# A change to a kernel

A Trainium2 kernel in Tile. Each change is traced through the code before it is run; then its result is given, and at the end why.

## The kernel

This version passes the check below.

~~~python
from contextlib import ExitStack
import numpy as np
import concourse.bass as bass
import concourse.tile as tile
from concourse import mybir
from concourse.masks import make_identity
from concourse._compat import with_exitstack
F32 = mybir.dt.float32
AF = mybir.ActivationFunctionType
ALU = mybir.AluOpType
AX = mybir.AxisListType
P = 128
S = 56
C = 128
WS = 7
SS = 3
SE = S + SS
NH = 4
HD = C // NH
WT = WS * WS
NWR = S // WS
RT = WS * S
NT = S * S
NM = 32
FF = 512
NF = FF // P
TC = 2 * S
NCH = NT // TC
NG = NT // (8 * S)
GT = 8 * S
NL = 4 * S
JP = 64
HB = 512
HALVES = (slice(0, P // 2), slice(P // 2, P))
SQRT_S = float(np.sqrt(float(S)))
QS = HD ** (-0.5)
FF_GROUPS = (HB, HB, HB, HB, HB, 320, 256)
FF_AT = (8, 9, 10, 12, 13, 14, 15)
PW = JP + WT
CONV_BEGIN = NWR + 3
@with_exitstack
def swin_fourier_kernel(
    ctx: ExitStack,
    tc: tile.TileContext,
    x: bass.AP,
    rpb_rev: bass.AP,
    w_qkv_t: bass.AP,
    w_proj_t: bass.AP,
    b_proj: bass.AP,
    w0: bass.AP,
    w1: bass.AP,
    W1: bass.AP,
    b1: bass.AP,
    W2: bass.AP,
    b2: bass.AP,
    shift_mask: bass.AP,
    group_avg: bass.AP,
    dct: bass.AP,
    idct_w: bass.AP,
    idct_h: bass.AP,
    out: bass.AP,
):
    nc = tc.nc
    NB = x.shape[0]
    const = ctx.enter_context(tc.tile_pool(name="const", bufs=1))
    big = ctx.enter_context(tc.tile_pool(name="big", bufs=1))
    work = ctx.enter_context(tc.tile_pool(name="work", bufs=2))
    small = ctx.enter_context(tc.tile_pool(name="small", bufs=2))
    psum = ctx.enter_context(tc.tile_pool(name="psum", bufs=2, space=bass.MemoryType.PSUM))
    dram = ctx.enter_context(tc.tile_pool(name="dram", bufs=2, space=bass.MemoryType.DRAM))
    def bank(tag, bufs):
        return psum.tile([P, HB], F32, tag=tag, name=tag, bufs=bufs)
    def attn_bank():
        return bank("pa", 4)
    def conv_bank():
        return bank("pc", 4)
    def chunks_of(t, b, n0, n1):
        tok = t[b].rearrange("h w c -> (h w) c")
        wrap = (S - SS) // 2
        if n0 < wrap:
            e = min(n1, wrap)
            part = tok[SS * S + n0 * TC : SS * S + e * TC].rearrange("(n p) c -> p n c", p=TC)
            yield n0, e, slice(0, TC), part
        if n0 <= wrap < n1:
            yield wrap, wrap + 1, slice(0, S), t[b, S - 1].unsqueeze(1)
            yield wrap, wrap + 1, slice(S, TC), t[b, 0].unsqueeze(1)
        if n1 > wrap + 1:
            a = max(n0, wrap + 1)
            t0 = (2 * a + SS) % S * S
            part = tok[t0 : t0 + (n1 - a) * TC].rearrange("(n p) c -> p n c", p=TC)
            yield a, n1, slice(0, TC), part
    def halved(dst, lhsT, rhs, start=True, stop=True):
        for p in range(0, dst.shape[0], P // 2):
            ps = slice(p, min(p + P // 2, dst.shape[0]))
            nc.tensor.matmul(dst[ps], lhsT=lhsT[:, ps], rhs=rhs, start=start, stop=stop)
    def load_part(t, b, k):
        h = NCH // 2
        for a, e, p, src in chunks_of(x, b, k * h, (k + 1) * h):
            nc.sync.dma_start(t[p, a:e], src)
    def load_image(b, parts=2):
        t = big.tile([TC, NCH, C], F32, tag="xl", name="xl", bufs=2)
        for k in range(parts):
            load_part(t, b, k)
        return t
    xls = {0: load_image(0)}
    FIRST = ("gavg", "wqkv", "bproj")
    def const_load(shape, src, name):
        t = const.tile(shape, F32, tag=name, name=name)
        (nc.scalar if name in FIRST else nc.sync).dma_start(t, src)
        return t
    ident = const.tile([P, P], F32, tag="ident", name="ident")
    make_identity(nc, ident)
    ident_x = const.tile([TC, 2, SE], F32, tag="ident_x", name="ident_x")
    for r in range(2):
        nc.vector.tensor_copy(ident_x[:, r, :S], ident[:TC, r * S : (r + 1) * S])
        nc.vector.tensor_copy(ident_x[:, r, S:], ident[:TC, r * S : r * S + SS])
    gavg = const_load([P, P], group_avg, "gavg")
    wqkv = const_load([P, 3 * C], w_qkv_t, "wqkv")
    wproj = const_load([P, C], w_proj_t, "wproj")
    bproj = const_load([TC, C], b_proj.partition_broadcast(TC), "bproj")
    rpb = work.tile([P, 4, C], F32, tag="zT", name="rpb").rearrange("p n c -> p (n c)")
    rpb = rpb[:, : NH * WT].rearrange("p (h y x) -> p h y x", h=NH, y=WS)
    nc.vector.memset(rpb, 0.0)
    span = 2 * WS - 1
    with nc.allow_non_contiguous_dma(reason="relative position bias, once"):
        cols = work.tile([P, 4, C], F32, tag="zT", name="rpb_cols").rearrange("p n c -> p (n c)")
        cols = cols[:WS, : NH * span * WS].rearrange("p (h y x) -> p h y x", h=NH, y=span)
        for ix in range(WS):
            src = bass.AP(
                rpb_rev.tensor, rpb_rev.offset + WS - 1 - ix, [[span, NH * span], [1, WS]]
            )
            (nc.scalar if ix % 2 else nc.sync).dma_start(
                cols[ix : ix + 1].rearrange("p h y x -> p (h y) x"), src.unsqueeze(0)
            )
        for iy in range(WS):
            nc.sync.dma_start(
                rpb[iy * WS : (iy + 1) * WS], cols[:, :, WS - 1 - iy : span - iy]
            )
    nc.sync.dma_start(rpb[JP : JP + WT], rpb[0:WT])
    mask_sb = work.tile([P, 4, C], F32, tag="sq", name="mask", bufs=1).rearrange("p n c -> p (n c)")
    mask_sb = mask_sb[:, : 4 * WT].rearrange("p (r k j) -> p r k j", r=2, k=2)
    nc.vector.memset(mask_sb, 0.0)
    for hh in range(2):
        rows = slice(hh * JP, hh * JP + WT)
        for k, src in enumerate((shift_mask[:, 0, 0:WT], shift_mask[:, 2, JP : JP + WT])):
            nc.sync.dma_start(mask_sb[rows, :, k], src.rearrange("r p j -> p r j"))
    NP = NWR // 2
    bm = const.tile([P, 2, 2, NP, 2, WT], F32, tag="bm", name="bm")
    nc.gpsimd.memset(bm, 0.0)
    rpb_f = rpb.rearrange("p (t u) y x -> p t u (y x)", u=2)
    def bias_and_mask(r):
        for t in range(2):
            for half in range(2):
                rows = slice(half * JP, half * JP + WT)
                for k, p0, p1 in ((0, 0, NP - half), (1, NP - half, NP)):
                    for p in range(p0, p1):
                        nc.vector.tensor_tensor(
                            bm[rows, r, t, p],
                            rpb_f[rows, t],
                            mask_sb[rows, r, k].unsqueeze(1).to_broadcast([WT, 2, WT]),
                            ALU.add,
                        )
    bias_and_mask(0)
    dct_w = const_load([TC, 2 * NM], dct, "dct_w")
    dct_h = const.tile([TC, 2 * NM], F32, tag="dct_h", name="dct_h")
    for r in range(0, TC, S):
        nc.sync.dma_start(dct_h[r : r + S - SS], dct[r + SS : r + S])
        nc.sync.dma_start(dct_h[r + S - SS : r + S], dct[r : r + SS])
    idctw = const.tile([P, 2 * S], F32, tag="idctw", name="idctw")
    idcth = const.tile([P, S, 2], F32, tag="idcth", name="idcth")
    with nc.allow_non_contiguous_dma(reason="constant, once"):
        for blk in range(8):
            li = blk // 4
            ls = slice(blk * NM // 2, (blk + 1) * NM // 2)
            modes = slice(blk // 2 * NM + blk % 2, (blk // 2 + 1) * NM, 2)
            nc.sync.dma_start(idctw[ls], idct_w[modes, li * 2 * S : (li + 1) * 2 * S])
            src = idct_h.rearrange("p (h r) -> p h r", r=4)[modes, :, 2 * li : 2 * li + 2]
            nc.sync.dma_start(idcth[ls, : S - SS], src[:, SS:])
            nc.sync.dma_start(idcth[ls, S - SS :], src[:, :SS])
    idcth = idcth.rearrange("p h r -> p (h r)")
    if NB > 1:
        xls[1] = load_image(1)
    w1sb = const_load([P, NM, C], w1, "w1sb")
    w0sb = const_load([P, NM, C], w0, "w0sb")
    wff1 = const_load([P, FF], W1, "wff1")
    b1sb = const_load([P, NF], b1.rearrange("(f p) -> p f", p=P), "b1sb")
    wff2 = const_load([P, NF, C], W2.rearrange("(f p) o -> p f o", p=P), "wff2")
    b2sb = const_load([P, C], b2.partition_broadcast(P), "b2sb")
    mhalf = const.tile([P, 1], F32, tag="mhalf", name="mhalf")
    nc.gpsimd.memset(mhalf, -0.5)
    gmean = const.tile([TC, P], F32, tag="gmean", name="gmean")
    nc.gpsimd.memset(gmean, 1.0 / (4 * NT))
    k_sb = big.tile([P, 2, NWR, WT], F32, tag="k", name="k")
    heads = const.tile([P, 2], F32, tag="heads", name="heads")
    nc.vector.memset(heads, 0.0)
    for h in range(NH):
        nc.vector.memset(heads[h * HD : (h + 1) * HD, h % 2 : h % 2 + 1], 1.0)
    q_sb = big.tile([P, RT + JP - WT], F32, tag="q", name="q")
    nc.gpsimd.memset(q_sb, 0.0)
    v_sb, a_sb = [], []
    for i in range(3):
        v_sb.append(big.tile([P, NWR // 2, C], F32, tag=f"v{i}", name=f"v{i}"))
        a_sb.append(big.tile([P, NH, NP, JP], F32, tag=f"a{i}", name=f"a{i}"))
        nc.gpsimd.memset(a_sb[i], 0.0)
    class Image:
        pass
    def image_begin(b):
        im = Image()
        im.b = b
        im.half = b not in xls
        im.x = load_image(b, 1) if im.half else xls.pop(b)
        im.xw, im.aT = {}, {}
        im.st = small.tile([P, NWR, 6], F32, tag="st0", name="st0", bufs=2)
        im.part = small.tile([TC, 2, C // 4, NWR], F32, tag="part", name="part", bufs=1)
        im.scr = dram.tile([S, S, C], F32, tag="scr", name="scr", bufs=2)
        return im
    def image_groups(im, i):
        pt = [attn_bank(), attn_bank()]
        pts = [
            p[:, : n * S].rearrange("p (j r s) -> p j r s", r=n, s=WS) for p, n in zip(pt, (8, 6))
        ]
        for c in range(7):
            nc.tensor.transpose(
                pts[c // 4][:, :, 2 * (c % 4) : 2 * (c % 4) + 2],
                im.x[:, WS * i // 2 + c],
                ident_x[:, :, SS:].rearrange("p r (j s) -> p j r s", s=WS),
            )
        for k in range(2):
            im.xw[i + k] = big.tile([P, RT + JP - WT], F32, tag="xw", name="xw", bufs=10)
            nc.gpsimd.memset(im.xw[i + k][:, RT:], 0.0)
            xw = im.xw[i + k][:, :RT]
            dst = xw.rearrange("p (j r s) -> p j r s", r=WS, s=WS)
            if k:
                nc.scalar.copy(dst[:, :, 0], pts[0][:, :, WS])
                nc.scalar.copy(
                    dst[:, :, 1:].rearrange("p j r s -> p j (r s)"),
                    pts[1].rearrange("p j r s -> p j (r s)"),
                )
            else:
                nc.scalar.copy(
                    dst.rearrange("p j r s -> p j (r s)"),
                    pts[0][:, :, :WS].rearrange("p j r s -> p j (r s)"),
                )
            nc.vector.bn_stats(im.st[:, i + k], xw)
        if im.b:
            image_bias(im, i)
    def image_bias(im, i):
        n0, n1 = WS * i // 2, WS * (i + 2) // 2
        for a, e in ((n0, n0 + 4), (n0 + 4, n1)):
            piece = im.x[:, a:e]
            nc.gpsimd.tensor_tensor(
                piece, piece, bproj.unsqueeze(1).to_broadcast([TC, e - a, C]), ALU.add
            )
    stat = const.tile([P, C // 4], F32, tag="stat", name="stat")
    nc.vector.memset(stat, 0.0)
    def image_norm(im):
        GR = C // 16
        def average(out, src):
            sums = small.tile([P, GR], F32, tag="gsums", name="gsums", bufs=2)
            nc.vector.tensor_reduce(
                sums, src.rearrange("p (g c) -> p g c", c=4), axis=AX.X, op=ALU.add
            )
            nc.vector.tensor_scalar(
                out.rearrange("p (g c) -> p g c", c=4),
                sums.unsqueeze(2).to_broadcast([P, GR, 4]),
                0.25,
                None,
                ALU.mult,
            )
        yield
        nc.vector.bn_aggr(stat[:, 0:2], im.st)
        turned = small.tile([P, 32], F32, tag="turned", name="turned", bufs=2)
        nc.vector.transpose(turned, stat)
        mean = small.tile([P, 2, 32], F32, tag="gmeans", name="gmeans", bufs=2)
        average(mean[:, 0], turned)
        nc.vector.tensor_tensor(turned, turned, mean[:, 0], ALU.subtract)
        nc.vector.tensor_tensor(turned, turned, turned, ALU.mult)
        average(mean[:, 1], turned)
        back = small.tile([P, 2, 32], F32, tag="back", name="back", bufs=2)
        nc.vector.transpose(
            back.rearrange("p k c -> p (k c)"), mean.rearrange("p k c -> p (k c)")
        )
        gm = back[:, 0, 0:1]
        nc.vector.tensor_scalar(im.xw[0][:, RT : RT + 1], gm, -1.0, None, ALU.mult)
        ve = small.tile([P, 1], F32, tag="ve", name="ve")
        nc.vector.scalar_tensor_tensor(
            out=ve, in0=back[:, 0, 1:2], scalar=1e-5, in1=back[:, 1, 0:1], op0=ALU.add, op1=ALU.add
        )
        rstd = small.tile([P, 1], F32, tag="rstd0", name="rstd0")
        nc.gpsimd.tensor_tensor(rstd, ve, mhalf, ALU.pow)
        im.w = work.tile([P, 3 * C], F32, tag="wn", name="wn")
        yield
        nb = small.tile([P, 1], F32, tag="nb0", name="nb0")
        nc.vector.scalar_tensor_tensor(
            out=nb, in0=gm, scalar=-1.0, in1=rstd, op0=ALU.mult, op1=ALU.mult
        )
        nc.scalar.mul(im.w, wqkv, rstd)
        yield
        pb = attn_bank()
        halved(pb[:, 0:1], wqkv[:, 2 * C :], nb)
        im.bias = small.tile([P, 5], F32, tag="bqkv", name="bqkv")
        nc.vector.tensor_copy(im.bias[:, 2:3], pb[:, 0:1])
        yield
    def attn_qk(im, i, first):
        n = RT if i else RT + 1
        q, src = q_sb, im.xw[i][:, :n]
        pq = attn_bank()
        halved(pq[:, :n], im.w[:, 0:C], src)
        if i == 0:
            nc.scalar.mul(im.bias[:, 0:1], pq[:, RT:n], QS)
        nc.scalar.activation(
            q[:, :RT], pq[:, :RT], AF.Identity, bias=im.bias[:, 0:1], scale=QS
        )
        pk = attn_bank()
        halved(pk[:, :n], im.w[:, C : 2 * C], src)
        if i == 0:
            for u in range(2):
                nc.scalar.mul(im.bias[:, 3 + u : 4 + u], pk[:, RT:n], heads[:, u : u + 1])
        pk3 = pk[:, :RT].rearrange("p (w j) -> p w j", j=WT)
        nc.scalar.activation(
            k_sb[:, 0], pk3, AF.Identity, bias=im.bias[:, 3:4], scale=heads[:, 0:1]
        )
        if first:
            nc.scalar.activation(
                k_sb[:, 1], pk3, AF.Identity, bias=im.bias[:, 4:5], scale=heads[:, 1:2]
            )
        else:
            nc.vector.tensor_scalar(
                k_sb[:, 1], pk3, heads[:, 1:2], im.bias[:, 4:5], ALU.mult, ALU.add
            )
    def attn_v(im, i, r):
        pv = attn_bank()
        for w in (0, 2, 1, 3, 4, 6, 5, 7):
            hs = HALVES[w // 2 % 2]
            j = w // 4 * 2 + w % 2
            nc.tensor.matmul(
                pv[hs, j * C : (j + 1) * C],
                lhsT=im.xw[i][:, w * WT : w * WT + JP],
                rhs=im.w[:, 2 * C : 3 * C],
                start=True,
                stop=True,
            )
        nc.scalar.copy(v_sb[r % 3].rearrange("j p c -> j (p c)"), pv)
    def attn_scores(im, i, r):
        q, a = q_sb, a_sb[r % 3]
        ps = [attn_bank(), attn_bank()]
        for pr in range(NP):
            for hp in range(2):
                cs = HALVES[hp]
                for e in range(2):
                    w = 2 * pr + e
                    nc.tensor.matmul(
                        ps[hp][HALVES[e], pr * 2 * WT : (pr + 1) * 2 * WT],
                        lhsT=q[cs, w * WT : w * WT + JP],
                        rhs=k_sb[cs, :, w],
                        start=True,
                        stop=True,
                    )
        for hp in range(2):
            nc.vector.tensor_tensor(
                a[:, 2 * hp : 2 * hp + 2, :, 0:WT].rearrange("p u w j -> p w u j"),
                ps[hp][:, :RT].rearrange("p (w u j) -> p w u j", u=2, j=WT),
                bm[:, i // (NWR - 1), hp],
                ALU.add,
            )
    def attn_max(r):
        a3 = a_sb[r % 3].rearrange("p t w j -> p (t w) j")[:, :, 0:WT]
        mx = small.tile([P, 2 * NWR], F32, tag="mx", name="mx")
        nc.vector.tensor_reduce(mx, a3, axis=AX.X, op=ALU.max)
        nc.gpsimd.tensor_tensor(
            a3, a3, mx.unsqueeze(2).to_broadcast([P, 2 * NWR, WT]), ALU.subtract
        )
    def attn_exp(r):
        a3 = a_sb[r % 3].rearrange("p t w j -> p (t w) j")[:, :, 0:WT]
        nc.scalar.activation(a3, a3, AF.Exp)
    def attn_divide(r):
        a3 = a_sb[r % 3].rearrange("p t w j -> p (t w) j")[:, :, 0:WT]
        sm = small.tile([P, 2 * NWR], F32, tag="sm", name="sm")
        nc.vector.tensor_reduce(sm, a3, axis=AX.X, op=ALU.add)
        rs = small.tile([P, 2 * NWR], F32, tag="rs", name="rs")
        nc.vector.reciprocal(rs, sm)
        nc.gpsimd.tensor_tensor(
            a3, a3, rs.unsqueeze(2).to_broadcast([P, 2 * NWR, WT]), ALU.mult
        )
    def attn_transpose(im, i, r):
        a = a_sb[r % 3]
        im.aT[i] = []
        for hf in range(2):
            pt = attn_bank()
            for h in range(NH):
                nc.tensor.transpose(
                    pt[:PW, h * P : h * P + PW],
                    a[:PW, h, 2 * hf : 2 * hf + 2].rearrange("p w j -> p (w j)")[:, :PW],
                    ident[:PW, :PW],
                )
            aT = work.tile([P, 4, P], F32, tag="aT", name="aT", bufs=4)
            src = pt[:PW].rearrange("p (m x) -> p m x", x=P)[:, :, :PW]
            if hf:
                nc.scalar.copy(aT[:PW, :, :PW], src)
            else:
                nc.vector.tensor_copy(aT[:PW, :, :PW], src)
            im.aT[i].append(aT)
    def attn_values(im, i, r):
        v = v_sb[r % 3]
        po = [attn_bank(), attn_bank()]
        HALF = RT // 2
        po4 = [p[:, :HALF].rearrange("p (r n s) -> p n r s", r=WS, s=WS) for p in po]
        for f in range(2):
            for e in range(2):
                for h in range(NH):
                    for u in range(2):
                        ks = slice(u * JP, u * JP + WT)
                        nc.tensor.matmul(
                            po4[u][h * HD : (h + 1) * HD, 2 * f + e],
                            lhsT=v[ks, 2 * f + e, h * HD : (h + 1) * HD],
                            rhs=im.aT[i][f][ks, h, e * JP : e * JP + WT],
                            start=True,
                            stop=True,
                        )
        if i % 2 == 0:
            im.oT = work.tile([P, 2 * RT], F32, tag="oT", name="oT")
        oT = im.oT
        oTr = oT[:, i % 2 * RT : (i % 2 + 1) * RT].rearrange("p (r x) -> p r x", x=S)
        for u in range(2):
            src = po[u][:, :HALF].rearrange("p (r f x) -> p r f x", r=WS, f=2)
            x0 = SS + u * 2 * WS
            if not u:
                dst = bass.AP(
                    oTr.tensor, oTr[:, :, x0:].offset, [oTr.ap[0], [S, WS], [4 * WS, 2], [1, 2 * WS]]
                )
                parts = [(dst, src)]
            else:
                n = S - 4 * WS - x0
                parts = [
                    (oTr[:, :, x0 : x0 + 2 * WS], src[:, :, 0]),
                    (oTr[:, :, S - n : S], src[:, :, 1, :n]),
                    (oTr[:, :, 0:SS], src[:, :, 1, n:]),
                ]
            for d, f in parts:
                if u:
                    nc.vector.tensor_scalar(d, f, im.bias[:, 2:3], None, ALU.add)
                else:
                    nc.scalar.activation(d, f, AF.Identity, bias=im.bias[:, 2:3])
    def attn_project(im, i):
        oT = im.oT
        n0, n1 = WS * i // 2, WS * (i + 1) // 2
        base = i // 2 * WS
        pp = attn_bank()
        for n in range(n0, n1):
            halved(
                pp[:TC, (n - n0) * C : (n - n0 + 1) * C],
                oT[:, (n - base) * TC : (n - base + 1) * TC],
                wproj,
            )
        piece = im.x[:, n0:n1]
        nc.vector.tensor_tensor(
            piece,
            pp[:TC, : (n1 - n0) * C].rearrange("p (n c) -> p n c", c=C),
            piece,
            ALU.add,
        )
        nc.sync.dma_start(
            im.scr[2 * n0 : 2 * n1].rearrange("(n r) w c -> (r w) n c", r=2), piece
        )
    def attn_sums(im, i):
        n0, n1 = WS * i // 2, WS * (i + 1) // 2
        piece = im.x[:, n0:n1]
        nc.vector.tensor_reduce(
            im.part[:, 0, :, i],
            piece.rearrange("p n (g c) -> p g n c", c=4),
            axis=AX.XY,
            op=ALU.add,
        )
        yield
        sq = work.tile([P, 4, C], F32, tag="sq", name="sq", bufs=1)[:TC, : n1 - n0]
        nc.scalar.activation(sq, piece, AF.Square)
        nc.vector.tensor_reduce(
            im.part[:, 1, :, i],
            sq.rearrange("p n (g c) -> p g n c", c=4),
            axis=AX.XY,
            op=ALU.add,
        )
        yield
    def fourier_stats(im):
        tot = small.tile([TC, 2, C // 4], F32, tag="tot", name="tot")
        nc.vector.tensor_reduce(
            tot.rearrange("p k g -> p (k g)"),
            im.part.rearrange("p k g i -> p (k g) i")[:, :, : NWR - 1],
            axis=AX.X,
            op=ALU.add,
        )
        yield
        pg = attn_bank()
        rows = (tot, im.part[:, :, :, NWR - 1])
        for k, t in enumerate(rows):
            t = t.rearrange("p k g -> p (k g)")
            halved(pg[:, : C // 2], gmean, t, start=(k == 0), stop=(k == 1))
        own = small.tile([P, 2, C // 4], F32, tag="own", name="own", bufs=1)
        nc.vector.scalar_tensor_tensor(
            out=own,
            in0=pg[:, : C // 2].rearrange("p (k g) -> p k g", k=2),
            scalar=4.0,
            in1=gavg.rearrange("p (g c) -> p g c", c=4)[:, :, 0]
            .unsqueeze(1)
            .to_broadcast([P, 2, C // 4]),
            op0=ALU.mult,
            op1=ALU.mult,
        )
        ms = small.tile([P, 2], F32, tag="ms", name="ms")
        nc.vector.tensor_reduce(ms, own, axis=AX.X, op=ALU.add)
        nm2 = small.tile([P, 1], F32, tag="nm2", name="nm2")
        nc.vector.scalar_tensor_tensor(
            out=nm2, in0=ms[:, 0:1], scalar=-1.0, in1=ms[:, 0:1], op0=ALU.mult, op1=ALU.mult
        )
        ve = small.tile([P, 1], F32, tag="ve1", name="ve1")
        nc.vector.scalar_tensor_tensor(
            out=ve, in0=nm2, scalar=1e-5, in1=ms[:, 1:2], op0=ALU.add, op1=ALU.add
        )
        rstd = small.tile([P, 1], F32, tag="rstd1", name="rstd1")
        nc.gpsimd.tensor_tensor(rstd, ve, mhalf, ALU.pow)
        shift = small.tile([P, 1], F32, tag="shift", name="shift")
        nc.vector.scalar_tensor_tensor(
            out=shift, in0=ms[:, 0:1], scalar=-SQRT_S, in1=rstd, op0=ALU.mult, op1=ALU.mult
        )
        im.rstd, im.shift = rstd, shift
        im.zT, im.zscr = {}, {}
        yield
    CH = 7
    def transform(im, width, g):
        if g == 0:
            y = big.tile([P, NM * S + JP - S], F32, tag="y", name="y", bufs=2)
            nc.gpsimd.memset(y[:, NM * S :], 0.0)
            if width:
                im.yw = y
            else:
                im.yh = y
        y = im.yw if width else im.yh
        if width:
            tok = im.x[:, CH * g : CH * (g + 1)]
        else:
            tok = im.cols.pop(g)
        dct_sb = dct_w if width else dct_h
        py = conv_bank()
        for c in range(CH):
            for hs in HALVES:
                nc.tensor.matmul(
                    py[hs, c * 2 * NM : (c + 1) * 2 * NM],
                    lhsT=tok[:, c, hs],
                    rhs=dct_sb,
                    start=True,
                    stop=True,
                )
        y = y[:, : NM * S].rearrange("p (k s) -> p k s", s=S)
        nc.scalar.mul(
            y[:, :, 2 * CH * g : 2 * CH * (g + 1)].rearrange("p k (n r) -> p k n r", r=2),
            py[:, : 2 * CH * NM].rearrange("p (n k r) -> p k n r", k=NM, r=2),
            im.rstd,
        )
        if g == NCH // CH - 1:
            nc.scalar.activation(y[:, 0], y[:, 0], AF.Identity, bias=im.shift)
    def load_columns(im, g):
        t = work.tile([TC, CH, C], F32, tag="htok", name="htok", bufs=2)
        src = im.scr.rearrange("h (n r) c -> r h n c", r=2)
        for r in range(2):
            nc.sync.dma_start(t[r * S : (r + 1) * S], src[r, :, CH * g : CH * (g + 1)])
        im.cols[g] = t
    def mix(im, width, g):
        y, wmix = (im.yw, w0sb) if width else (im.yh, w1sb)
        if g == 0:
            im.zscr[width] = dram.tile([S, 2, NM // 2, C], F32, tag="zscr", name="zscr", bufs=3)
        pz = conv_bank()
        for c in range(4):
            for u in range(2):
                k = 8 * g + 2 * c + u
                nc.tensor.matmul(
                    pz[u * JP : (u + 1) * JP, c * C : (c + 1) * C],
                    lhsT=y[:, k * S : k * S + JP],
                    rhs=wmix[:, k],
                    start=True,
                    stop=True,
                )
        z = work.tile([P, 4, C], F32, tag="z", name="z", bufs=3)
        nc.scalar.copy(z.rearrange("p k c -> p (k c)"), pz)
        for u in range(2):
            nc.sync.dma_start(
                im.zscr[width][:, u, 4 * g : 4 * g + 4], z[u * JP : u * JP + S]
            )
    LINES = [(l, min(16, S - l)) for l in range(0, S, 16)]
    def load_modes(im, width, g):
        l0, n = LINES[g]
        zT = work.tile([P, 4, C], F32, tag="zT", name="zT", bufs=2)
        nc.sync.dma_start(
            zT[:, : n // 4],
            im.zscr[width][l0 : l0 + n].rearrange("(m r) u k c -> (r u k) m c", r=4),
        )
        im.zT[width, g] = zT
    def modes_back(im, width, g):
        if not width and g == 0:
            im.xf = big.tile([P, S, S], F32, tag="xf", name="xf", bufs=2)
        zT = im.zT.pop((width, g))
        idct = idctw if width else idcth
        l0, n = LINES[g]
        nch = n // 4
        px = [conv_bank(), conv_bank()]
        for c in range(nch):
            for li, ls in enumerate(HALVES):
                for hs in HALVES:
                    nc.tensor.matmul(
                        px[li][hs, c * 2 * S : (c + 1) * 2 * S],
                        lhsT=zT[ls, c, hs],
                        rhs=idct[ls, :],
                        start=True,
                        stop=True,
                    )
        for li in range(2):
            src = px[li][:, : nch * 2 * S]
            if width:
                dst = im.xf[:, l0 : l0 + n].rearrange("p (c l r) w -> p l c (r w)", l=2, r=2)
                nc.vector.tensor_tensor(
                    dst[:, li], src.rearrange("p (c m) -> p c m", c=nch), dst[:, li], ALU.add
                )
            else:
                dst = im.xf[:, :, l0 : l0 + n].rearrange("p h (c l r) -> p l c h r", l=2, r=2)
                nc.scalar.copy(dst[:, li], src.rearrange("p (c h r) -> p c h r", c=nch, r=2))
    def ff_in(im, g):
        t0, n = sum(FF_GROUPS[:g]), FF_GROUPS[g]
        k, last = n // P, n % P
        xff = im.xf.rearrange("p r w -> p (r w)")
        scr_tok = im.scr.rearrange("h w c -> (h w) c")
        res = work.tile([P, 4, C], F32, tag="res", name="res")
        nc.sync.dma_start(
            res[:, :k], scr_tok[t0 : t0 + k * P].rearrange("(n p) c -> p n c", p=P)
        )
        if last:
            nc.sync.dma_start(res[:last, k], scr_tok[t0 + k * P : t0 + n])
        for c0, c1, m in ((0, k, P), (k, k + 1, last)):
            if m:
                nc.gpsimd.tensor_tensor(
                    res[:m, c0:c1],
                    res[:m, c0:c1],
                    b2sb[:m].unsqueeze(1).to_broadcast([m, c1 - c0, C]),
                    ALU.add,
                )
        im.res = res
        im.hid = []
        for f in range(NF):
            ph = conv_bank()
            halved(ph[:, :n], wff1[:, f * P : (f + 1) * P], xff[:, t0 : t0 + n])
            hf = work.tile([P, HB], F32, tag="hid", name="hid", bufs=NF)
            nc.scalar.activation(hf[:, :n], ph[:, :n], AF.Relu, bias=b1sb[:, f : f + 1])
            im.hid.append(hf)
    def ff_out(im, g):
        t0, n = sum(FF_GROUPS[:g]), FF_GROUPS[g]
        k, last = n // P, n % P
        res = im.res
        out_tok = out[im.b].rearrange("h w c -> (h w) c")
        chunks = [P] * k + ([last] if last else [])
        pf = conv_bank()
        for c, m in enumerate(chunks):
            for f in range(NF):
                halved(
                    pf[:m, c * C : (c + 1) * C],
                    im.hid[f][:, c * P : c * P + m],
                    wff2[:, f],
                    start=(f == 0),
                    stop=(f == NF - 1),
                )
        parts = [(0, k, P), (k, k + 1, last)]
        if im.b == NB - 1 and g == len(FF_GROUPS) - 1:
            parts = [(c, c + 1, m) for c, m in enumerate(chunks)]
        for c0, c1, m in parts:
            if m:
                nc.vector.tensor_tensor(
                    res[:m, c0:c1],
                    pf[:m, c0 * C : c1 * C].rearrange("p (n c) -> p n c", c=C),
                    res[:m, c0:c1],
                    ALU.add,
                )
        c = 0
        while c < len(chunks):
            m = chunks[c]
            o = t0 + c * P + SS * S
            if o < NT < o + m:
                nc.sync.dma_start(out_tok[o:NT], res[: NT - o, c])
                nc.sync.dma_start(out_tok[: o + m - NT], res[NT - o : m, c])
                c += 1
                continue
            e = c + 1
            while len(parts) == 2 and e < len(chunks) and chunks[e] == m and (o >= NT or o + (e + 1 - c) * m <= NT):
                e += 1
            o %= NT
            nc.sync.dma_start(
                out_tok[o : o + (e - c) * m].rearrange("(n p) c -> p n c", p=m), res[:m, c:e]
            )
            c = e
    images = {}
    def row(r):
        return (images[r // NWR], r % NWR) if 0 <= r < NB * NWR else (None, 0)
    def fourier(cycle):
        b, c = divmod(cycle - CONV_BEGIN, NWR)
        return [(images[b - k], c + k * NWR) for k in (1, 0) if 0 <= b - k < NB]
    def back_groups(c):
        if c in (5, 6, 7, 8):
            return [(c >= 7, (c + 1) % 2 * 2 + j) for j in range(2)]
        return []
    def load_back(cycle):
        for im, c in fourier(cycle):
            for width, g in back_groups(c):
                load_modes(im, width, g)
    def nothing():
        while True:
            yield
    def load_first(cycle):
        for im, c in fourier(cycle):
            if c == 0:
                load_columns(im, 0)
                load_columns(im, 1)
    def halves_first(cycle, norm):
        for im, c in fourier(cycle):
            if c == 0:
                im.stats = fourier_stats(im)
                im.cols = {}
                next(im.stats)
        last, j = row(cycle - 4)
        sums = attn_sums(last, j) if last and cycle > CONV_BEGIN else nothing()
        next(sums)
        im, i = row(cycle)
        if im:
            attn_qk(im, i, False)
        next(norm)
        next(sums)
        for im, c in fourier(cycle):
            if c in FF_AT:
                ff_in(im, FF_AT.index(c))
        for im, c in fourier(cycle):
            if c == 0:
                next(im.stats)
    def has_ff(cycle):
        return any(c in FF_AT for _, c in fourier(cycle))
    def half_columns(cycle, rest=False):
        for im, c in fourier(cycle):
            if rest and c != 3:
                continue
            if c == 0:
                for g in range(4):
                    transform(im, True, g)
            elif c in (1, 2):
                for g in (2 * c - 2, 2 * c - 1):
                    transform(im, False, g)
                    if c == 1:
                        load_columns(im, g + 2)
            elif c == 3:
                for g in range(2):
                    mix(im, False, g + 2 * rest)
            elif c in (4, 5):
                for g in (2 * c - 8, 2 * c - 7):
                    mix(im, True, g)
    def quarters(cycle):
        im, i = row(cycle)
        if im:
            attn_scores(im, i, cycle)
        for im, c in fourier(cycle):
            for width, g in back_groups(c):
                modes_back(im, width, g)
    def eighths(cycle):
        im, i = row(cycle - 3)
        if im:
            attn_values(im, i, cycle - 3)
    def full(cycle):
        for k in (2, 1) if cycle % 2 == 0 else ():
            im, i = row(cycle - k)
            if im:
                attn_transpose(im, i, cycle - k)
            if k == 2 and row(cycle)[0]:
                attn_max(cycle)
        next_groups(cycle)
    def next_groups(cycle):
        b, i = divmod(cycle, NWR)
        if b + 1 < NB:
            for j in {(4 if b == 0 else 5): (0, 2), (5 if b == 0 else 6): (4, 6)}.get(i, ()):
                image_groups(images[b + 1], j)
    def last_out(cycle):
        for im, c in fourier(cycle):
            if c in FF_AT:
                ff_out(im, FF_AT.index(c))
    def halves_last(cycle, norm):
        im, i = row(cycle)
        if im:
            attn_v(im, i, cycle)
        if has_ff(cycle):
            half_columns(cycle)
        half_columns(cycle, True)
        load_back(cycle + 1)
        next_begin(cycle)
        load_first(cycle)
        next(norm)
        if row(cycle)[0]:
            attn_exp(cycle)
            attn_divide(cycle)
        im, j = row(cycle - 3)
        if im:
            last_out(cycle)
            attn_project(im, j)
        next(norm)
    def next_begin(cycle):
        b, i = divmod(cycle, NWR)
        if b + 1 < NB and i == 3:
            images[b + 1] = image_begin(b + 1)
        if b + 1 < NB and i == 4 and images[b + 1].half:
            load_part(images[b + 1].x, b + 1, 1)
    def first_rows(cycle, norm):
        im, i = row(cycle)
        if im:
            attn_qk(im, i, True)
        if cycle:
            attn_exp(cycle - 1)
        im3, i3 = row(cycle - 3)
        if im3:
            attn_values(im3, i3, cycle - 3)
        im2, i2 = row(cycle - 2)
        if im2:
            attn_transpose(im2, i2, cycle - 2)
        if cycle:
            attn_divide(cycle - 1)
        if im:
            attn_scores(im, i, cycle)
            attn_max(cycle)
        if im3:
            attn_project(im3, i3)
        next(norm)
        last, j = row(cycle - 4)
        if last:
            for _ in attn_sums(last, j):
                pass
        if im:
            attn_v(im, i, cycle)
        if cycle < NWR // 2:
            image_bias(im, 2 * cycle)
        if cycle == 1:
            bias_and_mask(1)
        next(norm)
        next_begin(cycle)
        next_groups(cycle)
        if cycle == CONV_BEGIN - 1:
            attn_exp(cycle)
            attn_divide(cycle)
            for _ in attn_sums(im3, i3):
                pass
            last, j = row(cycle - 1)
            attn_transpose(last, j, cycle - 1)
        next(norm)
    ET = mybir.EngineType
    with tc.manual_schedule(engines={ET.PE, ET.Activation, ET.DVE, ET.Pool}):
        images[0] = image_begin(0)
        for i in range(0, NWR, 2):
            image_groups(images[0], i)
        for _ in image_norm(images[0]):
            pass
        norm = nothing()
        for cycle in range(NB * NWR + CONV_BEGIN + FF_AT[-1] - NWR + 1):
            if cycle < CONV_BEGIN:
                first_rows(cycle, norm)
            else:
                halves_first(cycle, norm)
                if not row(cycle - 3)[0]:
                    half_columns(cycle)
                    half_columns(cycle, True)
                    load_first(cycle)
                    last_out(cycle)
                    quarters(cycle)
                    load_back(cycle + 1)
                    continue
                if not has_ff(cycle):
                    half_columns(cycle)
                eighths(cycle)
                quarters(cycle)
                if row(cycle)[0] and cycle % 2:
                    attn_max(cycle)
                full(cycle)
                halves_last(cycle, norm)
            b, i = divmod(cycle, NWR)
            norm = nothing()
            if i == (NWR - 2 if b else NWR - 3) and b + 1 < NB:
                norm = image_norm(images[b + 1])
                next(norm)
def _constants():
    inner, edge = np.zeros(WS, np.int64), (np.arange(WS) >= WS - SS).astype(np.int64)
    mask = np.zeros((2, 3, P, WT), np.float32)
    for r, rows in enumerate((inner, edge)):
        for s in range(3):
            for half in range(2):
                cols = edge if (s == 2 and half == 1) else inner
                region = (2 * rows[:, None] + cols[None, :]).reshape(-1)
                m = np.where(region[:, None] != region[None, :], -100.0, 0.0)
                mask[r, s, half * JP : half * JP + WT] = m
    gavg = np.kron(np.eye(C // 4), np.full((4, 4), 0.25)).astype(np.float32)
    n = np.arange(S)
    d = np.cos(np.pi * (n[None, :] + 0.5) * np.arange(NM)[:, None] / S) * np.sqrt(2.0 / S)
    d[0] = np.sqrt(1.0 / S)
    two, four = np.eye(2), np.eye(4)
    dct = np.einsum("rq,kw->rwkq", two, d).reshape(TC, 2 * NM)
    idct_w = np.einsum("rq,kw->rkqw", four, d).reshape(4 * NM, NL)
    idct_h = np.einsum("rq,kh->rkhq", four, d).reshape(4 * NM, NL)
    out = {"shift_mask": mask, "group_avg": gavg, "dct": dct}
    out |= {"idct_w": idct_w, "idct_h": idct_h}
    return {k: np.ascontiguousarray(v, dtype=np.float32) for k, v in out.items()}
def kernel(**inputs):
    import concourse.bacc as _bacc
    from concourse.bass_utils import run_bass_kernel_spmd as _run
    x = np.asarray(inputs["x"])
    given = {
        "x": x,
        "rpb_rev": np.asarray(inputs["L0_conv_rpb_table"])[::-1].T,
        "w_qkv_t": np.asarray(inputs["L0_conv_w_qkv"]).T,
        "w_proj_t": np.asarray(inputs["L0_conv_w_proj"]).T,
        "b_proj": inputs["L0_conv_b_proj"],
        "w0": np.asarray(inputs["L1_conv_w0"]).transpose(0, 2, 1),
        "w1": np.asarray(inputs["L1_conv_w1"]).transpose(0, 2, 1),
        "W1": inputs["L1_conv_W1"],
        "b1": inputs["L1_conv_b1"],
        "W2": inputs["L1_conv_W2"],
        "b2": inputs["L1_conv_b2"],
    }
    given |= _constants()
    nc = _bacc.Bacc("TRN2", target_bir_lowering=False, num_devices=1)
    arrays, args = {}, []
    for name, a in given.items():
        a = np.ascontiguousarray(a)
        arrays[f"in_{name}_dram"] = a
        args.append(
            nc.dram_tensor(
                f"in_{name}_dram", a.shape, mybir.dt.from_np(a.dtype), kind="ExternalInput"
            ).ap()
        )
    args.append(nc.dram_tensor("out_0_dram", x.shape, F32, kind="ExternalOutput").ap())
    with tile.TileContext(nc) as tc:
        swin_fourier_kernel(tc, *args)
    r = _run(nc, [arrays], core_ids=[0])
    return r.results[0]["out_0_dram"]
~~~

## The check

Each version is built for the chip and then run in the instruction-level simulator with its race detector on. The run must end, and the outputs must be finite and agree with the reference within bounds. A version can fail by a data race, a semaphore race, a deadlock, NaN or inf, wrong values, a read of memory that it has not written, or a refusal by the build. The simulator fills memory that was never written with NaN and refuses most reads of bytes that still belong to an earlier tile. Tile gives a tile its slot at its first write; tiles of one tag take their slots in the order in which the code first writes them, while other ready work may be reordered; a deadlock over slots is found when the kernel is built.

## Change 1, to the kernel above

~~~diff
--- before.py
+++ after.py
@@ -148,19 +148,19 @@
     bm = const.tile([P, 2, 2, NP, 2, WT], F32, tag="bm", name="bm")
     nc.gpsimd.memset(bm, 0.0)
     rpb_f = rpb.rearrange("p (t u) y x -> p t u (y x)", u=2)
-    def bias_and_mask(r):
-        for t in range(2):
-            for half in range(2):
-                rows = slice(half * JP, half * JP + WT)
-                for k, p0, p1 in ((0, 0, NP - half), (1, NP - half, NP)):
-                    for p in range(p0, p1):
-                        nc.vector.tensor_tensor(
-                            bm[rows, r, t, p],
-                            rpb_f[rows, t],
-                            mask_sb[rows, r, k].unsqueeze(1).to_broadcast([WT, 2, WT]),
-                            ALU.add,
-                        )
-    bias_and_mask(0)
+    def bias_and_mask(r, part):
+        t, half = divmod(part, 2)
+        rows = slice(half * JP, half * JP + WT)
+        for k, p0, p1 in ((0, 0, NP - half), (1, NP - half, NP)):
+            for p in range(p0, p1):
+                nc.vector.tensor_tensor(
+                    bm[rows, r, t, p],
+                    rpb_f[rows, t],
+                    mask_sb[rows, r, k].unsqueeze(1).to_broadcast([WT, 2, WT]),
+                    ALU.add,
+                )
+    for part in range(4):
+        bias_and_mask(0, part)
     dct_w = const_load([TC, 2 * NM], dct, "dct_w")
     dct_h = const.tile([TC, 2 * NM], F32, tag="dct_h", name="dct_h")
     for r in range(0, TC, S):
@@ -215,7 +215,7 @@
         im.scr = dram.tile([S, S, C], F32, tag="scr", name="scr", bufs=2)
         return im
     def image_groups(im, i):
-        pt = [attn_bank(), attn_bank()]
+        pt = [conv_bank() if i % 4 else attn_bank() for _ in range(2)]
         pts = [
             p[:, : n * S].rearrange("p (j r s) -> p j r s", r=n, s=WS) for p, n in zip(pt, (8, 6))
         ]
@@ -289,6 +289,7 @@
         rstd = small.tile([P, 1], F32, tag="rstd0", name="rstd0")
         nc.gpsimd.tensor_tensor(rstd, ve, mhalf, ALU.pow)
         im.w = work.tile([P, 3 * C], F32, tag="wn", name="wn")
+        im.bias = small.tile([P, 5], F32, tag="bqkv", name="bqkv")
         yield
         nb = small.tile([P, 1], F32, tag="nb0", name="nb0")
         nc.vector.scalar_tensor_tensor(
@@ -298,7 +299,6 @@
         yield
         pb = attn_bank()
         halved(pb[:, 0:1], wqkv[:, 2 * C :], nb)
-        im.bias = small.tile([P, 5], F32, tag="bqkv", name="bqkv")
         nc.vector.tensor_copy(im.bias[:, 2:3], pb[:, 0:1])
         yield
     def attn_qk(im, i, first):
@@ -622,10 +622,9 @@
             else:
                 dst = im.xf[:, :, l0 : l0 + n].rearrange("p h (c l r) -> p l c h r", l=2, r=2)
                 nc.scalar.copy(dst[:, li], src.rearrange("p (c h r) -> p c h r", c=nch, r=2))
-    def ff_in(im, g):
+    def load_residual(im, g):
         t0, n = sum(FF_GROUPS[:g]), FF_GROUPS[g]
         k, last = n // P, n % P
-        xff = im.xf.rearrange("p r w -> p (r w)")
         scr_tok = im.scr.rearrange("h w c -> (h w) c")
         res = work.tile([P, 4, C], F32, tag="res", name="res")
         nc.sync.dma_start(
@@ -633,6 +632,22 @@
         )
         if last:
             nc.sync.dma_start(res[:last, k], scr_tok[t0 + k * P : t0 + n])
+        im.next_res = res
+    def ff_in(im, g):
+        t0, n = sum(FF_GROUPS[:g]), FF_GROUPS[g]
+        xff = im.xf.rearrange("p r w -> p (r w)")
+        im.res = im.next_res
+        im.hid = []
+        for f in range(NF):
+            ph = conv_bank()
+            halved(ph[:, :n], wff1[:, f * P : (f + 1) * P], xff[:, t0 : t0 + n])
+            hf = work.tile([P, HB], F32, tag="hid", name="hid", bufs=NF)
+            nc.scalar.activation(hf[:, :n], ph[:, :n], AF.Relu, bias=b1sb[:, f : f + 1])
+            im.hid.append(hf)
+    def ff_residual(im, g):
+        n = FF_GROUPS[g]
+        k, last = n // P, n % P
+        res = im.res
         for c0, c1, m in ((0, k, P), (k, k + 1, last)):
             if m:
                 nc.gpsimd.tensor_tensor(
@@ -641,14 +656,6 @@
                     b2sb[:m].unsqueeze(1).to_broadcast([m, c1 - c0, C]),
                     ALU.add,
                 )
-        im.res = res
-        im.hid = []
-        for f in range(NF):
-            ph = conv_bank()
-            halved(ph[:, :n], wff1[:, f * P : (f + 1) * P], xff[:, t0 : t0 + n])
-            hf = work.tile([P, HB], F32, tag="hid", name="hid", bufs=NF)
-            nc.scalar.activation(hf[:, :n], ph[:, :n], AF.Relu, bias=b1sb[:, f : f + 1])
-            im.hid.append(hf)
     def ff_out(im, g):
         t0, n = sum(FF_GROUPS[:g]), FF_GROUPS[g]
         k, last = n // P, n % P
@@ -707,6 +714,8 @@
         for im, c in fourier(cycle):
             for width, g in back_groups(c):
                 load_modes(im, width, g)
+            if c in FF_AT:
+                load_residual(im, FF_AT.index(c))
     def nothing():
         while True:
             yield
@@ -727,7 +736,7 @@
         im, i = row(cycle)
         if im:
             attn_qk(im, i, False)
-        next(norm)
+        next(norm, None)
         next(sums)
         for im, c in fourier(cycle):
             if c in FF_AT:
@@ -735,6 +744,9 @@
         for im, c in fourier(cycle):
             if c == 0:
                 next(im.stats)
+        for im, c in fourier(cycle):
+            if c in FF_AT:
+                ff_residual(im, FF_AT.index(c))
     def has_ff(cycle):
         return any(c in FF_AT for _, c in fourier(cycle))
     def half_columns(cycle, rest=False):
@@ -777,7 +789,7 @@
     def next_groups(cycle):
         b, i = divmod(cycle, NWR)
         if b + 1 < NB:
-            for j in {(4 if b == 0 else 5): (0, 2), (5 if b == 0 else 6): (4, 6)}.get(i, ()):
+            for j in ({4: (0, 2), 5: (4, 6)} if b == 0 else {6: (0, 2, 4, 6)}).get(i, ()):
                 image_groups(images[b + 1], j)
     def last_out(cycle):
         for im, c in fourier(cycle):
@@ -793,7 +805,7 @@
         load_back(cycle + 1)
         next_begin(cycle)
         load_first(cycle)
-        next(norm)
+        next(norm, None)
         if row(cycle)[0]:
             attn_exp(cycle)
             attn_divide(cycle)
@@ -801,7 +813,7 @@
         if im:
             last_out(cycle)
             attn_project(im, j)
-        next(norm)
+        next(norm, None)
     def next_begin(cycle):
         b, i = divmod(cycle, NWR)
         if b + 1 < NB and i == 3:
@@ -827,7 +839,7 @@
             attn_max(cycle)
         if im3:
             attn_project(im3, i3)
-        next(norm)
+        next(norm, None)
         last, j = row(cycle - 4)
         if last:
             for _ in attn_sums(last, j):
@@ -836,27 +848,27 @@
             attn_v(im, i, cycle)
         if cycle < NWR // 2:
             image_bias(im, 2 * cycle)
-        if cycle == 1:
-            bias_and_mask(1)
-        next(norm)
+        for part in {1: (0,), 2: (1,), 3: (2, 3)}.get(cycle, ()):
+            bias_and_mask(1, part)
+        if cycle == NWR - 1:
+            next(norm, None)
         next_begin(cycle)
         next_groups(cycle)
         if cycle == CONV_BEGIN - 1:
+            for _ in attn_sums(im3, i3):
+                pass
             attn_exp(cycle)
             attn_divide(cycle)
-            for _ in attn_sums(im3, i3):
-                pass
             last, j = row(cycle - 1)
             attn_transpose(last, j, cycle - 1)
-        next(norm)
     ET = mybir.EngineType
     with tc.manual_schedule(engines={ET.PE, ET.Activation, ET.DVE, ET.Pool}):
         images[0] = image_begin(0)
         for i in range(0, NWR, 2):
             image_groups(images[0], i)
-        for _ in image_norm(images[0]):
-            pass
-        norm = nothing()
+        norm = image_norm(images[0])
+        for _ in range(3):
+            next(norm)
         for cycle in range(NB * NWR + CONV_BEGIN + FF_AT[-1] - NWR + 1):
             if cycle < CONV_BEGIN:
                 first_rows(cycle, norm)
@@ -879,10 +891,9 @@
                 full(cycle)
                 halves_last(cycle, norm)
             b, i = divmod(cycle, NWR)
-            norm = nothing()
             if i == (NWR - 2 if b else NWR - 3) and b + 1 < NB:
                 norm = image_norm(images[b + 1])
-                next(norm)
+                next(norm, None)
 def _constants():
     inner, edge = np.zeros(WS, np.int64), (np.arange(WS) >= WS - SS).astype(np.int64)
     mask = np.zeros((2, 3, P, WT), np.float32)
~~~

### Trace

**Step 1, hunks in order.**
- `bias_and_mask(r, part)`: the `t`/`half` loops become a part index 0..3; touches `bm`, `rpb` (tag `zT`), `mask_sb` (tag `sq`, bufs=1).
- `image_groups`: banks come from `pc` when `i % 4`, otherwise `pa`.
- `image_norm`: the `im.bias` tile() call moves two stages earlier.
- `ff_in` is split into `load_residual` (tag `res`, `im.next_res`), `ff_in`, and `ff_residual`.
- `load_back` also calls `load_residual`.
- `next(norm)` becomes `next(norm, None)`; its per-cycle counts change.
- `ff_residual` runs late in `halves_first`.
- `next_groups`: for b>=1 all four groups run at i=6 (tag `xw`, bufs=10).
- `first_rows`: r=1 mask parts are spread over cycles 1, 2, 3; at cycle 10 `attn_sums` precedes exp.
- Prologue: three `next(norm)`; `norm` is no longer reset each cycle.

**Step 2, bias_and_mask coverage.** `divmod(part, 2)` gives (0,0), (0,1), (1,0), (1,1), the same four pairs as before. For r=0 all four run up front. For r=1: part 0 in cycle 1, part 1 in cycle 2, parts 2 and 3 in cycle 3. The reader is `bm[:, i // (NWR - 1), hp]`, which picks r=1 only for i=7, first in cycle 7. All four parts precede it, on the same DVE order with Tile's dependency.

**Step 3, lifetime of the mask tile.** Does the later read of `mask_sb` cross the next user of `sq`, which has one slot? The next tile of that tag is written in `attn_sums`, called in `first_rows` for `row(cycle - 4)`. At cycle 3 that is row(-1), giving None; the first call is cycle 4. The last mask read is in cycle 3, so it comes first in code. `rpb` is in tag `zT` with 2 slots; the next writer is `load_modes`, at c=5, cycle 15 after a load in cycle 14. No overlap.

**Step 4, generator for image 0.** The stages are: A up to the first yield (nothing); B statistics, `im.xw[0][:, RT]`, `rstd`, tile() of `im.w` and `im.bias`; C `nb` and `im.w`; D the `pb` product and `im.bias[:, 2:3]`. Three prologue calls run A, B, C. Cycle 0 runs `attn_qk` first: it needs `im.w` (C), the RT column (B), and writes bias columns 0, 3, 4 before reading them. `im.bias` exists as a name since B. The single `next(norm, None)` of cycle 0 runs D. Column 2 is read by `attn_values`, first at cycle 3. Written in time. Cycle 1 exhausts the generator, and the default None absorbs it.

**Step 5, generator for image 1.** The end of cycle 5 (b=0, i=5) creates it and runs A. Cycle 6 runs B. Its `bn_aggr` needs all 8 entries of `im.st`: groups 0, 2 are at cycle 4 and 4, 6 at cycle 5, both earlier. Cycle 7 runs C, then `if cycle == NWR - 1: next(norm, None)` runs D. Cycle 8 enters `attn_qk` for image 1 with `im.w` ready. `rstd` and `gm` cross from cycle 6 to 7, but their tags have two slots and no other image allocates them in between. Is a stale `norm` harmful in cycles 8 to 10? It only exhausts and returns None.

**Step 6, generator for image 2, if there is one.** Created at the end of cycle 14 (i=6). Cycle 15 makes three calls: one in `halves_first` (B), two in `halves_last` (C, D). Cycle 16 needs the result. `wn` and `bqkv` have two slots; image 0's last reads were at cycles 7 and 10. Free.

**Step 7, xw slots.** For b=1 all groups come in `full(14)`, needing 8 new tiles. Rows 0..5 of image 1 have finished `attn_v` by cycle 13. Row 6 still needs `attn_v` later in cycle 14, and row 7 needs everything: 2 live. 8+2 = 10 equals bufs=10. By rotation the 24th tile (index 23) takes over index 13, image 1's row 5, released in cycle 13. It fits exactly, without a wait on later code. At cycle 5 image 1's last tile, index 15, reuses index 5, row 5 of image 0; `attn_v` precedes `next_groups` there. The source `im.x` was begun at cycle 11 and its second part loaded at 12, ahead of 14.

**Step 8, PSUM.** Groups 2 and 6 use `pc`, 4 banks; groups 0 and 4 use `pa`, 4 banks; total 8, unchanged. Both tiles of a group are allocated, transposed into and drained by `nc.scalar.copy` inside the same call. No conv tile is held open across `image_groups`: in cycle 14 `modes_back` has issued its drains before `full`, and `ff_out` comes later. Each group of a later matmul begins with `start=True`, so the bits left by transposes do not matter. The shape [128, 512] fits 8*56=448 columns.

**Step 9, residual path.** Every FF cycle c in FF_AT needs `next_res` from the cycle before. `load_back(cycle + 1)` is called in `halves_last` and in the tail branch. c=8 at cycle 19 is loaded in 18; c=12 is loaded in cycle c=11, although 11 is not in FF_AT; the last, c=15, in c=14. Does the load overwrite `im.res` before `last_out(cycle)`? It sets only `next_res`; `im.res` changes in the next `ff_in`. Only one image per cycle has c in 8..15, since `fourier` gives c+8 and c.
Slots: in `halves_last` res k+1 can be written before `ff_out(k)`, with k live; it needs k-1 gone, whose store was issued in an earlier cycle. Two slots suffice. Source: image 0's `scr` is fully written by `attn_project` at cycle 10, before 18; image 1's by 18, before 26. Tile orders the DRAM accesses. These reads of `scr` now come sooner than before.
The bias add, `ff_residual`, reads `res` after the load and precedes `ff_out`. For n=320: k=2, last=64; rows and chunks loaded match those added. For n=256, last=0 is skipped. Its operands are SBUF on GpSimd, legal.

**Step 10, cycle 10 swap.** `attn_sums(im3, i3)` for row 7 follows `attn_project(im3, i3)` in code, so `piece` is final. Row 6's sums ran earlier and released `sq`. `halves_first(11)` uses `nothing()` for sums, so row 7 is not missed or doubled. `attn_exp(10)`, `attn_divide(10)` and the transpose of row 9 keep their order.

**Step 11, weighing.** No missing writer, cycle of slots or lost value was found. The riskiest new accesses are the cycle-3 reads of `mask_sb`, closed by `last, j = row(cycle - 4)`, and the exact 10-tile `xw` fit, closed by `attn_v` for row 5 in cycle 13. The forecast is that this version will pass.

Verdict before the run: it passes the check (chance of passing: 90 in 100).

### Result

The version passed the check. It also gave the right result on a Trainium2 chip.

## Why change 1 passed

A near version deadlocked:

~~~text
DeadlockException: Deadlock detected!
Tile sq_708 (needed by I-709, InstActivation from kernel.py::476) is waiting for a slot of tag 'sq' (without tag= or offset=, a tile's tag is its name) of pool 'work' (bufs=1); all of that tag's slots are held by mask_114.
Tile pa_769 (needed by I-770, InstMatmult from kernel.py::95) is waiting for a slot of tag 'pa' (without tag= or offset=, a tile's tag is its name) of pool 'psum' (bufs=4); all of that tag's slots are held by pa_711, pa_725, pa_726, pa_765.
[cut]
~~~

From that version to this one:

~~~diff
--- before.py
+++ after.py
@@ -779,10 +779,10 @@
         if im:
             attn_values(im, i, cycle - 3)
-    def full(cycle, early):
+    def full(cycle):
         for k in (2, 1) if cycle % 2 == 0 else ():
             im, i = row(cycle - k)
             if im:
                 attn_transpose(im, i, cycle - k)
-            if k == 2 and row(cycle)[0] and not early:
+            if k == 2 and row(cycle)[0]:
                 attn_max(cycle)
         next_groups(cycle)
@@ -849,6 +849,6 @@
         if cycle < NWR // 2:
             image_bias(im, 2 * cycle)
-        if 1 <= cycle <= 4:
-            bias_and_mask(1, cycle - 1)
+        for part in {1: (0,), 2: (1,), 3: (2, 3)}.get(cycle, ()):
+            bias_and_mask(1, part)
         if cycle == NWR - 1:
             next(norm, None)
@@ -885,13 +885,9 @@
                 if not has_ff(cycle):
                     half_columns(cycle)
-                early = cycle < 2 * NWR + 3 and cycle % 2 == 0
-                if early:
-                    full(cycle, early)
                 eighths(cycle)
                 quarters(cycle)
-                if row(cycle)[0] and (cycle % 2 or early):
+                if row(cycle)[0] and cycle % 2:
                     attn_max(cycle)
-                if not early:
-                    full(cycle, early)
+                full(cycle)
                 halves_last(cycle, norm)
             b, i = divmod(cycle, NWR)
~~~

The easiest break is the one-slot tag `sq`, shared by `mask_sb` and the squares in `attn_sums`. This version finishes all r=1 mask parts by cycle 3 through `{1: (0,), 2: (1,), 3: (2, 3)}`. In `first_rows`, `last, j = row(cycle - 4)` first gives a row in cycle 4, so the first `AF.Square` into a new `sq` tile follows the last mask read.

The near version used `if 1 <= cycle <= 4: bias_and_mask(1, cycle - 1)`. In cycle 4, `attn_sums(row 0)` stands earlier in the code than part 3. The Square needs the slot that `mask_114` holds. Under `manual_schedule`, the DVE reduce of the squares precedes the part-3 adds that would release the mask, so neither proceeds. The message names this pair: `sq_708`, needed by an InstActivation, with the slot held by `mask_114`. The `pa_769` wait is likely a consequence of the stalled engines. The near version also differed in the `early` handling of `full`; that change alone is not run, but the message's first line does not need it.

The deciding rule is one slot per `bufs=1` tag, given at first write and released after the last access. It comes from the check's statement and the message. The near version gave no program for the chip.

The trace in hindsight. Step 3 decided it: it named tag `sq`, cycle 4 and the last mask read in cycle 3, which is the pair in the message.

Step 3 is false in "at c=5, cycle 15 after a load in cycle 14": `divmod(cycle - CONV_BEGIN, NWR)` with 11 and 8 puts c=5 at cycle 16, loaded in cycle 15. Its conclusion stands.

Step 8 is false in "in cycle 14 modes_back has issued its drains before full": cycle 14 has c=3, and `back_groups(3)` returns `[]`, so no `modes_back` runs.

The pass on this input settles the builder's slot order for the batch tested. NB is not printed, so the third-image parts of steps 6 and 7 may be not run.

To carry over. When reads of a setup tile are spread over later cycles of a manually scheduled kernel, find the next tile of its one-slot tag and check that the last read comes before that tile's first write in code order, cycle by cycle.
